# Re-dividing the eight PSUM banks between the attention scores, the value accumulator and the shared ring of units and items

A Trainium2 kernel in raw Bass, reviewed for correctness before it was run.

## The reference

~~~python
import numpy as np
import jax
import jax.numpy as jnp
def _softmax(x, axis=-1):
    return jax.nn.softmax(x, axis=axis)
def _gelu(x):
    return jax.nn.gelu(x, approximate=True)
def _silu(x):
    return jax.nn.silu(x)
def _sigmoid(x):
    return jax.nn.sigmoid(x)
def _layernorm(x, axis=-1, eps=1e-05):
    m = jnp.mean(x, axis=axis, keepdims=True)
    v = jnp.var(x, axis=axis, keepdims=True)
    return (x - m) / jnp.sqrt(v + eps)
def _scatter_add(tgt, idx, src, axis=0):
    return tgt.at[idx].add(src)
def _segment_sum(src, seg, n):
    return jax.ops.segment_sum(src, seg, n)
kernel_name = 'mk_seq_preln_d1_jaxref_r4_0fe826'
def setup_inputs(seed: int=0):
    np.random.seed(seed)
    _w = jnp.asarray
    def _L0_attn_setup():
        import jax, jax.numpy as jnp
        import numpy as np
        N_HEADS = 16
        key = jax.random.key(seed)
        ks = jax.random.split(key, 6)
        B, C, E = (2, 512, 256)
        s = 1.0 / np.sqrt(E)
        return {'x': jax.random.normal(ks[0], (B, C, E), jnp.float32), 'Wq': jax.random.normal(ks[1], (E, E), jnp.float32) * s, 'Wk': jax.random.normal(ks[2], (E, E), jnp.float32) * s, 'Wv': jax.random.normal(ks[3], (E, E), jnp.float32) * s, 'Wo': jax.random.normal(ks[4], (E, E), jnp.float32) * s, 'bo': jnp.zeros((E,), jnp.float32)}
    _L0_attn_in = _L0_attn_setup()
    def _L0_ffn_setup():
        import jax, jax.numpy as jnp
        import numpy as np
        BLOCK_SIZE = 32
        FP6_E2M3_MAX = 7.5
        def _build_fp6_e2m3_grid():
            vals = set()
            for bits in range(64):
                s = bits >> 5 & 1
                e = bits >> 3 & 3
                m = bits & 7
                v = m / 8.0 if e == 0 else (1.0 + m / 8.0) * 2.0 ** (e - 1)
                vals.add(-v if s else v)
            return np.array(sorted(vals), dtype=np.float32)
        _GRID = jnp.asarray(_build_fp6_e2m3_grid())
        def _nearest_on_grid(x, grid):
            idx = jnp.clip(jnp.searchsorted(grid, x), 0, grid.shape[0] - 1)
            idx_lo = jnp.maximum(idx - 1, 0)
            v_hi = grid[idx]
            v_lo = grid[idx_lo]
            return jnp.where(jnp.abs(x - v_lo) <= jnp.abs(x - v_hi), v_lo, v_hi)
        def _mx_quantize(t, eps=1e-30):
            rows, K = t.shape
            blocks = t.reshape(rows, K // BLOCK_SIZE, BLOCK_SIZE)
            scales = jnp.maximum(jnp.max(jnp.abs(blocks), axis=-1) / FP6_E2M3_MAX, eps)
            q = _nearest_on_grid(blocks / scales[..., None], _GRID)
            return (q, scales)
        key = jax.random.key(seed)
        k1, k2, k3 = jax.random.split(key, 3)
        x = jax.random.normal(k1, (8, 2048, 256), dtype=jnp.float32)
        weight = jax.random.normal(k2, (256, 256), dtype=jnp.float32) * 0.02
        bias = jax.random.normal(k3, (256,), dtype=jnp.float32) * 0.02
        return {'x': x, 'weight': weight, 'bias': bias}
    _L0_ffn_in = _L0_ffn_setup()
    _d = {'L0_attn_x': _L0_attn_in['x'], 'L0_attn_Wq': _L0_attn_in['Wq'], 'L0_attn_Wk': _L0_attn_in['Wk'], 'L0_attn_Wv': _L0_attn_in['Wv'], 'L0_attn_Wo': _L0_attn_in['Wo'], 'L0_attn_bo': _L0_attn_in['bo'], 'L0_ffn_weight': _L0_ffn_in['weight'], 'L0_ffn_bias': _L0_ffn_in['bias']}
    _x0 = _d['L0_attn_x']
    _d['L0_attn_x'] = jax.random.normal(jax.random.fold_in(jax.random.key(seed), 1), (4, 2048, 256), dtype=_x0.dtype)
    del _x0
    return _d
def reference(L0_attn_x, L0_attn_Wq, L0_attn_Wk, L0_attn_Wv, L0_attn_Wo, L0_attn_bo, L0_ffn_weight, L0_ffn_bias):
    def _L0_attn_ref(x, Wq, Wk, Wv, Wo, bo):
        import jax, jax.numpy as jnp
        import numpy as np
        N_HEADS = 16
        B, C, E = x.shape
        H = N_HEADS
        D = E // H
        q = (x @ Wq).reshape(B, C, H, D).transpose(0, 2, 1, 3)
        k = (x @ Wk).reshape(B, C, H, D).transpose(0, 2, 1, 3)
        v = (x @ Wv).reshape(B, C, H, D).transpose(0, 2, 1, 3)
        scores = jnp.einsum('bhqd,bhkd->bhqk', q, k)
        causal = jnp.tril(jnp.ones((C, C), dtype=bool))
        scores = jnp.where(causal, scores, -jnp.inf)
        attn = jax.nn.softmax(scores / jnp.sqrt(jnp.float32(E)), axis=-1)
        ctx = jnp.einsum('bhqk,bhkd->bhqd', attn, v)
        ctx = ctx.transpose(0, 2, 1, 3).reshape(B, C, E)
        return ctx @ Wo + bo
    def _L0_ffn_ref(x, weight, bias):
        import jax, jax.numpy as jnp
        import numpy as np
        BLOCK_SIZE = 32
        FP6_E2M3_MAX = 7.5
        def _build_fp6_e2m3_grid():
            vals = set()
            for bits in range(64):
                s = bits >> 5 & 1
                e = bits >> 3 & 3
                m = bits & 7
                v = m / 8.0 if e == 0 else (1.0 + m / 8.0) * 2.0 ** (e - 1)
                vals.add(-v if s else v)
            return np.array(sorted(vals), dtype=np.float32)
        _GRID = jnp.asarray(_build_fp6_e2m3_grid())
        def _nearest_on_grid(x, grid):
            idx = jnp.clip(jnp.searchsorted(grid, x), 0, grid.shape[0] - 1)
            idx_lo = jnp.maximum(idx - 1, 0)
            v_hi = grid[idx]
            v_lo = grid[idx_lo]
            return jnp.where(jnp.abs(x - v_lo) <= jnp.abs(x - v_hi), v_lo, v_hi)
        def _mx_quantize(t, eps=1e-30):
            rows, K = t.shape
            blocks = t.reshape(rows, K // BLOCK_SIZE, BLOCK_SIZE)
            scales = jnp.maximum(jnp.max(jnp.abs(blocks), axis=-1) / FP6_E2M3_MAX, eps)
            q = _nearest_on_grid(blocks / scales[..., None], _GRID)
            return (q, scales)
        batch_shape = x.shape[:-1]
        in_features = x.shape[-1]
        x2 = x.astype(jnp.float32).reshape(-1, in_features)
        w2 = weight.astype(jnp.float32)
        xq, xs = _mx_quantize(x2)
        wq, ws = _mx_quantize(w2)
        xd = (xq * xs[..., None]).reshape(x2.shape)
        wd = (wq * ws[..., None]).reshape(w2.shape)
        out = xd @ wd.T + bias
        return out.reshape(*batch_shape, -1)
    x = L0_attn_x
    x = x + _L0_attn_ref(_layernorm(x, axis=-1), L0_attn_Wq, L0_attn_Wk, L0_attn_Wv, L0_attn_Wo, L0_attn_bo)
    x = x + _L0_ffn_ref(_layernorm(x, axis=-1), L0_ffn_weight, L0_ffn_bias)
    return x
_drawn_inputs = setup_inputs
def setup_inputs(seed=0):
    import zlib
    import numpy as np
    out = dict(_drawn_inputs(seed))
    spreads = {'L0_attn_bo': (0.0, 0.1)}
    factors = {'L0_ffn_bias': 2.938}
    for name, (base, spread) in spreads.items():
        noise = np.random.default_rng([zlib.crc32(name.encode()), seed]).standard_normal(out[name].shape)
        drawn = base * np.exp(spread * noise) if base else spread * noise
        out[name] = jnp.asarray(drawn.astype(out[name].dtype))
    for name, factor in factors.items():
        out[name] = (out[name] * factor).astype(out[name].dtype)
    return out
~~~

## The kernel before

This version passed the check below.

Parts that the change does not touch are left out, as marked.

~~~python
import concourse.bass as bass
from concourse import mybir
from contextlib import ExitStack
F32 = mybir.dt.float32
BF16 = mybir.dt.bfloat16
I32 = mybir.dt.int32
ALU = mybir.AluOpType
ACT = mybir.ActivationFunctionType
AX = mybir.AxisListType
P = 128
B, C, E = 4, 2048, 256
H, D = 16, 16
HG = 4
NG = B * H // HG
CHUNK = 512
NCH = B * C // CHUNK
TILES = CHUNK // P
QC = C // CHUNK
KB = C // P
EH = E // P
LEVELS = 3
ROWS = 6 * D
VW = D + 1
SCALE = 1.0 / float(E) ** 0.5
EPS = 1e-5
MASKED = -1e38
BLOCK = 32
FP6_MAX = 7.5
MIN_SCALE = 1e-30
ROUND = 1.5 * 2.0 ** 20
EXPONENT = 0x7F800000
# ... lines 32 to 38 left out
NK = NG * QC
QCS = [k % QC for k in range(NK)]
SIZES = [TILES * (qc + 1) for qc in QCS]
FIRSTS = [sum(SIZES[:k]) for k in range(NK)]
STEPS = [(k, kb) for k in range(NK) for kb in key_blocks(QCS[k])]
NS = len(STEPS)
DIAGONAL = [s for s, (k, kb) in enumerate(STEPS) if kb >= TILES * QCS[k]]
DIAGONAL_NO = {s: n for n, s in enumerate(DIAGONAL)}
GROUP_STEPS = NS // NG
NPROBS = 4
UNITS, UNIT_STEPS = [], []
for k in range(NK):
    for t in range(TILES * QCS[k], TILES * (QCS[k] + 1)):
        for c in range(QCS[k] + 1):
            j = t % TILES
            heads = 1 if c < QCS[k] or j > 1 else 4 // (j + 1)
            UNIT_STEPS.append([len(UNITS) + i for i in range(HG // heads)])
            UNITS += [(k, t, c, i * heads, heads) for i in range(HG // heads)]
UNITS_DONE = [sum(1 for u in UNITS if u[0] <= k) for k in range(NK)]
def unit_width(n):
    k, t, c, first, heads = UNITS[n]
    return CHUNK if c < QCS[k] else (t % TILES + 1) * P
PRO = 19
MAX_LEAD = 21
SLOTS = range(-PRO, NS + 200)
# ... lines 64 to 71 left out
UNITS_AT = {p: [n for m in range(max_steps_until(p - 1) if p > -PRO else 0, max_steps_until(p))
                for n in UNIT_STEPS[m]] for p in SLOTS}
MAX_DONE = [min(p for p in SLOTS if max_steps_until(p) >= FIRSTS[k] + SIZES[k]) for k in range(NK)]
AT, FILLED = {}, {}
# ... lines 76 to 155 left out
    for a in range(2):
        p = (vector(p, 0.6, "quick_divide", n, a) if quick else pool(p + gap * (1 - a), 1.3, "divide", n, a))
    p = vector(p + gap, 0.75, "exponent", n)
    p = vector(p, 0.75, "shift_high", n)
    p = vector(p, 0.75, "shift_low", n)
    q = p
    for a in range(2):
        q = pool(q + gap * (1 - a), 1.35, "odd", n, a)
        q = pool(q, 1.35, "odd_back", n, a)
    for a in range(2):
        if quick:
            p = vector(p, 0.6, "quick_even", n, a)
            p = vector(p, 0.6, "quick_even_back", n, a)
        else:
            q = pool(q, 1.35, "even", n, a)
            q = pool(q, 1.35, "even_back", n, a)
    p = max(p, q)
    for a in range(2):
        p = vector(p + gap * (1 - a), 0.6, "grid", n, a)
    for a in range(2):
        p = pool(p + gap * (1 - a), 1.3, "dequantise", n, a)
    p += 1
    for e in range(EH):
        p = item(p, 0.45, "turn_xd", n, e)
    p += 2 - quick
    for a in range(2):
        p = item(p, 1.95, "feed", n, a)
        spend("vector", p + 1, 0.7)
    sync(p + 2, "store_out", n)
    return p + 2
for k in range(NK):
    p = vector(MAX_DONE[k], 0.3, "maximum", k)
    p = pool(p + 1, 0.9, "split_max", k)
    p = item(p + 1, 0.15, "turn_max", k)
    sync(p + 1, "load_max", k)
    assert p + 3 <= FIRSTS[k] or k < 1, (k, p, FIRSTS[k])
    done_at = FIRSTS[k] + SIZES[k] + 1
    p = item(done_at + 1, 0.45, "turn_acc", k)
    spend("vector", p + 1, 0.7)
    sync(p + 2, "store_ctx", k)
PROJECTED = {}
for n in range(QC):
    PROJECTED[n] = place_project(n, -PRO + 3 * n)
OUT_AT, DONE_AT = {}, {}
for b in range(B):
    if b + 1 < B:
        for c in range(QC):
            n = QC * (b + 1) + c
            PROJECTED[n] = place_project(n, 160 * b + 4 + 30 * c)
            assert PROJECTED[n] + 3 < 160 * b + 138 + 6 * c, (n, PROJECTED[n])
    for c in range(QC):
        n = QC * b + c
        k = (QC * (b + 1) - 1) * QC + c
        ready = FIRSTS[k] + SIZES[k] + 6
        free = DONE_AT[n - 1 if n <= NCH - QC else n - 2] + 1 if n else 0
        if late(n) and c == 1:
            free = OUT_AT[n - 1] + 4
        OUT_AT[n] = max(ready, free)
        DONE_AT[n] = place_output(n, OUT_AT[n])
for g in range(NG):
    for c in range(QC):
        p = max(GROUP_STEPS * (g - 1) + 2 + 3 * c, -PRO)
        n = QC * (g // QC) + c
        p = max(p, PROJECTED[n] + 1)
        sync(p, "load_rows", g, c)
        sync(max(p, GROUP_STEPS * (g - 1) + 5 + 3 * c), "load_values", g, c)
vector(-PRO + 4, 3.0, "weights", 0)
vector(-PRO + 6, 3.0, "weights", 1)
item(-PRO + 10, 0.5, "turn_weights")
SLOTS = range(-PRO, max(p for kind, p in AT) + 3)
SCORE_BANKS, ACC_BANK, RING_BANKS = [0, 1, 2], 3, [4, 5, 6, 7]
RING = len(RING_BANKS)
ITEM_KINDS = ("turn_max", "turn_acc", "turn_x", "project", "project_v", "turn_weights", "turn_ctx", "attend", "turn_xd",
              "feed")
BY_SCALAR = ("turn_x", "project", "project_v", "turn_max", "turn_ctx", "turn_xd")
def share(things, slot, slots):
    return things[slot * len(things) // slots:(slot + 1) * len(things) // slots]
USES = []
UNIT_USE, ITEM_USE, ITEM_NO = {}, {}, {}
n_scalar = n_vector = 0
for p in SLOTS:
    for n in UNITS_AT.get(p, []):
        UNIT_USE[n] = len(USES)
        USES.append(("unit", n + 1))
    for kind in ITEM_KINDS:
        for which in at(kind, p):
            what = (kind, *which)
            ITEM_USE[what] = len(USES)
            if kind in BY_SCALAR:
                n_scalar += 1
                ITEM_NO[what] = n_scalar
                USES.append(("scalar", n_scalar))
            else:
                n_vector += 1
                ITEM_NO[what] = n_vector
                USES.append(("vector", n_vector))
def out_set(n):
    return n % 2 if late(n) else 0
def before_in_set(n):
    same = [m for m in range(n) if out_set(m) == out_set(n)]
    return (same[-1] if same else None), len(same)
def layer_kernel(nc, x, wq, wk, wv, wo, bo, wf, bf, out):
    qk_scratch = nc.dram_tensor("qk_scratch", [2, LEVELS, E, B * C], BF16, kind="Internal").ap()
    v_scratch = nc.dram_tensor("v_scratch", [B, QC, H // HG, P, TILES * HG * VW], F32, kind="Internal").ap()
    ctx_scratch = nc.dram_tensor("ctx_scratch", [B, QC, H // HG, P, TILES * HG * D], F32, kind="Internal").ap()
    x_dram = x.rearrange("b (n j p) e -> (b n) p j e", p=P, j=TILES)
    out_dram = out.rearrange("b (n j p) e -> (b n) p j e", p=P, j=TILES)
    with ExitStack() as stack:
        def sbuf(name, shape, dt=F32):
            return stack.enter_context(nc.sbuf_tensor(name, [P] + shape, dt))
        def sem(name):
            return stack.enter_context(nc.semaphore(name))
        ident = sbuf("ident", [P])
        identb = sbuf("identb", [P], BF16)
        maskb = sbuf("maskb", [P], BF16)
        zerob = sbuf("zerob", [CHUNK], BF16)
        onesb = sbuf("onesb", [P], BF16)
        half_power = sbuf("half_power", [TILES])
        w_q = sbuf("w_q", [EH, E])
        w_k = sbuf("w_k", [EH, E])
        w_v = sbuf("w_v", [EH, E])
        w_o = sbuf("w_o", [EH, E])
        w_f = sbuf("w_f", [EH, E])
        w_fT = sbuf("w_fT", [EH, E])
        bias_in = [sbuf(f"bias_in{i}", [E]) for i in range(2)]
        bias_part = sbuf("bias_part", [LEVELS, E], BF16)
        bias_sum = sbuf("bias_sum", [E])
        bias_rows = [sbuf(f"bias_rows{i}", [E], BF16) for i in range(2)]
        k_rows = [sbuf(f"k_rows{u}", [HG, C], BF16) for u in range(2)]
        q_rows = [sbuf(f"q_rows{u}", [QC, HG, CHUNK], BF16) for u in range(2)]
        v_in = [sbuf(f"v_in{u}", [KB, HG * VW]) for u in range(2)]
        probs = [sbuf(f"probs{u}", [HG, CHUNK]) for u in range(NPROBS)]
        acc_sb = sbuf("acc_sb", [CHUNK])
        max_parts = [sbuf(f"max_parts{u}", [HG, TILES, QC]) for u in range(2)]
        neg_rest = [sbuf(f"neg_rest{u}", [HG * TILES]) for u in range(2)]
        neg_max = [sbuf(f"neg_max{u}", [LEVELS, HG * TILES], BF16) for u in range(2)]
        max_rows = [sbuf(f"max_rows{u}", [P], BF16) for u in range(2)]
        inv_den = sbuf("inv_den", [TILES, HG])
        ctx_out = [sbuf(f"ctx_out{u}", [TILES, HG, D]) for u in range(2)]
        stats = sbuf("stats", [TILES, 6])
        moments = sbuf("moments", [TILES, 2])
        inv_dev = sbuf("inv_dev", [TILES])
        shop = [sbuf("shop", [2 * TILES * E + 2 * EH * CHUNK + 2 * CHUNK + LEVELS * CHUNK
                              + 2 * H // HG * TILES * HG * VW]),
                sbuf("out_shop", [8 * TILES * E])]
# ... lines 301 to 305 left out
        x_in = [view(0, TILES * E).rearrange("p (j e) -> p j e", j=TILES) for u in range(2)]
        xnT = [view(0, EH * CHUNK).rearrange("p (e n) -> p e n", e=EH) for u in range(2)]
        proj = [view(0, CHUNK) for u in range(2)]
        parts = [view(0, LEVELS * CHUNK // 2).bitcast(BF16).rearrange("p (l n) -> p l n", l=LEVELS) for u in range(2)]
        v_out = [view(0, H // HG * TILES * HG * VW).rearrange("p (g j h d) -> p g j h d", g=H // HG, j=TILES, h=HG)
                 for u in range(2)]
        ctx_in, outT, x_mid, grid_in, shift_hi, shift_lo, odd_sum, grid = ([None] * 2 for i in range(8))
        for w in range(2):
            taken[0] = 0
            s = 1 - w
            ctx_in[w] = view(s, TILES * E).rearrange("p (j e) -> p j e", j=TILES)
            outT[w] = view(s, EH * CHUNK).rearrange("p (e n) -> p e n", e=EH)
            x_mid[w] = view(s, TILES * E).rearrange("p (j e) -> p j e", j=TILES)
            grid_in[w], shift_hi[w], shift_lo[w], odd_sum[w], grid[w] = (view(s, TILES * E) for i in range(5))
        NB = TILES * E // BLOCK
        HALF = TILES * E // 2
# ... lines 322 to 327 left out
        psum = stack.enter_context(nc.psum_tensor("psum", [P, 8, CHUNK], F32))
        bank = [psum[:, i, :] for i in range(8)]
        acc_bank = bank[ACC_BANK]
        def ring_bank(use):
            return bank[RING_BANKS[use % RING]]
        consts_ready = sem("consts_ready")
        const_step = sem("const_step")
# ... lines 335 to 360 left out
        scores_ready = sem("scores_ready")
        probs_ready = sem("probs_ready")
        probs_masked = sem("probs_masked")
        values_done = sem("values_done")
# ... lines 365 to 381 left out
        NW = 5
        N_WEIGHTS = NW * 16 + 2 * LEVELS * 16
        def wait(eng, semaphore, value):
            if value > 0:
                eng.wait_ge(semaphore, value)
        def emptied(eng, use):
            if use >= RING:
                by, count = USES[use - RING]
                if by == "unit":
                    eng.wait_ge(unit_used, count)
# ... lines 392 to 395 left out
        K_STACK = ((0, 3, 0, 1), (3, 2, 0, 1), (5, 1, 0, 1))
        Q_STACK = ((0, 3, 0, 0), (3, 2, 1, 0), (5, 1, 2, 0))
        @block.sync
        def _(sp):
# ... lines 400 to 410 left out
            def store_qk(r):
                n, m = divmod(r, 4)
                sp.wait_ge(low_ready, r + 1)
                sp.dma_start(qk_scratch[m // 2, :, (m % 2) * P:(m % 2 + 1) * P, n * CHUNK:(n + 1) * CHUNK]
                             .rearrange("l p n -> p l n"), parts[r % 2]).then_inc(qk_stored[r % 2], 16)
            def store_v(n):
# ... lines 417 to 420 left out
            def load_rows(g, c):
# ... lines 422 to 424 left out
                if g >= 2:
                    sp.wait_ge(scores_ready, (g - 1) * GROUP_STEPS * HG)
                tokens, head_row = n * CHUNK, (g % QC) * HG * D
                for which, rows, stack_ in ((0, q_rows, Q_STACK), (1, k_rows, K_STACK)):
                    for first, count, part, step in stack_:
                        for r in range(count):
                            src = qk_scratch[which, part + step * r, head_row:head_row + HG * D, tokens:tokens + CHUNK]
                            dst = rows[u][(first + r) * D:(first + r + 1) * D]
                            dst = dst[:, :, c * CHUNK:(c + 1) * CHUNK] if which else dst[:, c, :, :]
                            sp.dma_start(dst, src.rearrange("(h r) n -> r h n", h=HG)).then_inc(kq_loaded[u][c], 16)
            def load_values(g, c):
# ... lines 436 to 455 left out
            def load_out(n):
# ... lines 457 to 467 left out
                for g in range(H // HG):
                    sp.dma_start(ctx_in[w][:, :, g * HG * D:(g + 1) * HG * D],
                                 ctx_scratch[b, c, g].rearrange("p (j n) -> p j n", j=TILES)
                                 ).then_inc(ctx_loaded[w], 16)
                wait(sp, y_stored[w], 16 * times)
                sp.dma_start(x_mid[w], x_dram[n]).then_inc(x_again[w], 16)
            def store_out(n):
# ... lines 475 to 501 left out
        def _(pool):
# ... lines 503 to 518 left out
            def mask(s):
                k, kb = STEPS[s]
                j = kb - TILES * QCS[k]
                pool.wait_ge(probs_ready, (s + 1) * HG)
                tri = probs[s % NPROBS][:, :, j * P:(j + 1) * P]
                nc.gpsimd.affine_select(out=tri, in_=tri, compare_op=ALU.is_ge, fill=0.0, base=0,
                                        pattern=[[0, HG], [1, P]], channel_multiplier=-1).then_inc(probs_masked, 1)
# ... lines 526 to 528 left out
            def deviation(n):
                pool.wait_ge(moments_ready, n + 1)
                wait(pool, xn_ready, 2 * n)
                inverse_deviation(inv_dev[:, :], moments[:, :, 1]).then_inc(deviation_ready, 1)
            def normal(n, a):
# ... lines 534 to 538 left out
            def split(r):
                v = r % 2
                pool.wait_ge(scalar_emptied, ITEM_NO["project", r // 4, r % 4])
                wait(pool, qk_stored[v], 16 * (r // 2))
                link(nc.gpsimd.tensor_copy(parts[v][:, 0, :], proj[v]))
                nc.gpsimd.tensor_tensor(out=proj[v], in0=proj[v], in1=parts[v][:, 0, :], op=ALU.subtract
# ... lines 545 to 592 left out
                w = out_set(n)
                before, times = before_in_set(n)
                pool.wait_ge(shifts_ready, n + 1)
                if before is not None:
                    pool.wait_ge(grid_ready, 2 * before + 2)
                link(nc.gpsimd.tensor_tensor(out=half(odd_sum[w], a), in0=half(grid_in[w], a), in1=half(shift_hi[w], a),
                                             op=ALU.add))
            def odd_back(n, a):
                w = out_set(n)
                nc.gpsimd.tensor_tensor(out=half(odd_sum[w], a), in0=half(odd_sum[w], a), in1=half(shift_hi[w], a),
                                        op=ALU.subtract).then_inc(odd_ready, 1)
            def even(n, a):
                w = out_set(n)
                before, times = before_in_set(n)
                pool.wait_ge(shifts_ready, n + 1)
                if before is not None:
                    pool.wait_ge(for_scalar, ITEM_NO["turn_xd", before, EH - 1])
                link(nc.gpsimd.tensor_tensor(out=half(grid[w], a), in0=half(grid_in[w], a), in1=half(shift_lo[w], a),
                                             op=ALU.add))
            def even_back(n, a):
                w = out_set(n)
                nc.gpsimd.tensor_tensor(out=half(grid[w], a), in0=half(grid[w], a), in1=half(shift_lo[w], a),
                                        op=ALU.subtract).then_inc(even_ready, 1)
            def dequantise(n, a):
                w = out_set(n)
                pool.wait_ge(grid_ready, 2 * n + a + 1)
                nc.gpsimd.tensor_tensor(out=blocks(grid[w], a), in0=blocks(grid[w], a),
                                        in1=per_block(block_scale[w], a), op=ALU.mult).then_inc(xd_ready, 1)
            for u in range(2):
                nc.gpsimd.memset(k_rows[u][ROWS:ROWS + LEVELS, :, :], 1.0).then_inc(rows_of_ones, 1)
                pool.wait_ge(rows_of_ones, u + 1)
            for p in SLOTS:
                if p - 1 in DIAGONAL_NO:
                    mask(p - 1)
                for k, in at("split_max", p):
                    split_max(k)
                for n, in at("deviation", p):
                    deviation(n)
                for n, a in at("normal", p):
                    normal(n, a)
                for r, in at("split", p):
                    split(r)
                for r, in at("split_low", p):
                    split_low(r)
                for n, in at("deviation2", p):
                    deviation2(n)
                for n, a in at("normal2", p):
                    normal2(n, a)
                for n, a in at("divide", p):
                    divide(n, a)
                for n, a in at("odd", p):
                    odd(n, a)
                for n, a in at("odd_back", p):
                    odd_back(n, a)
                for n, a in at("even", p):
                    even(n, a)
                for n, a in at("even_back", p):
                    even_back(n, a)
                for n, a in at("dequantise", p):
                    dequantise(n, a)
        @block.scalar
        def _(act):
            act.wait_ge(zeros_ready, 1)
            def probabilities(s, h):
                k, kb = STEPS[s]
                a = max(kb - TILES * QCS[k], 0) * P
                n = s * HG + h
                if h == 0:
                    wait(act, values_done, s - NPROBS + 1)
                act.wait_ge(scores_ready, n + 1)
                nc.scalar.activation(probs[s % NPROBS][:, h, a:CHUNK], bank[SCORE_BANKS[n % 3]][:, a:CHUNK], ACT.Exp,
                                     scale=SCALE).then_inc(probs_ready, 1)
            def copy_acc(k):
                act.wait_ge(values_done, FIRSTS[k] + SIZES[k])
                if k:
                    act.wait_ge(for_vector, ITEM_NO["turn_acc", k - 1])
                nc.scalar.copy(acc_sb[:, :], acc_bank).then_inc(acc_copied, 1)
            def take_turned_max(k):
                act.wait_ge(for_scalar, ITEM_NO["turn_max", k])
                wait(act, row_loaded[k % 2], 48 * (k // 2))
                nc.scalar.copy(max_rows[k % 2][0:LEVELS * HG * TILES, :],
                               ring_bank(ITEM_USE["turn_max", k])[0:LEVELS * HG * TILES, :].bitcast(BF16)[:, 0:P]
                               ).then_inc(scalar_emptied, 1)
            def take_turned_x(n, e):
                act.wait_ge(for_scalar, ITEM_NO["turn_x", n, e])
                nc.scalar.copy(xnT[n % 2][:, e, :], ring_bank(ITEM_USE["turn_x", n, e])).then_inc(scalar_emptied, 1)
            def take_projected(n, m):
                r = 4 * n + m
                act.wait_ge(for_scalar, ITEM_NO["project", n, m])
                wait(act, low_ready, r - 1)
                nc.scalar.copy(proj[r % 2], ring_bank(ITEM_USE["project", n, m])).then_inc(scalar_emptied, 1)
            def take_projected_v(n, j):
                act.wait_ge(for_scalar, ITEM_NO["project_v", n, j])
                wait(act, v_stored[n % 2], 16 * (n // 2))
                nc.scalar.copy(v_out[n % 2][:, :, 2 * j:2 * j + 2, :, 0:D],
                               ring_bank(ITEM_USE["project_v", n, j])
                               .rearrange("p (j g h d) -> p g j h d", j=2, g=H // HG, h=HG)
                               ).then_inc(scalar_emptied, 1)
            def take_turned_ctx(n, e):
                w = out_set(n)
                before, times = before_in_set(n)
                act.wait_ge(for_scalar, ITEM_NO["turn_ctx", n, e])
                if before is not None:
                    act.wait_ge(for_vector, ITEM_NO["feed", before, 1])
                nc.scalar.copy(outT[w][:, e, :], ring_bank(ITEM_USE["turn_ctx", n, e])).then_inc(scalar_emptied, 1)
            def take_turned_xd(n, e):
                act.wait_ge(for_scalar, ITEM_NO["turn_xd", n, e])
                act.wait_ge(for_vector, ITEM_NO["attend", n, 1])
                nc.scalar.copy(outT[out_set(n)][:, e, :], ring_bank(ITEM_USE["turn_xd", n, e])
                               ).then_inc(scalar_emptied, 1)
            def take_items(p):
                for k, in at("turn_max", p):
                    take_turned_max(k)
                for n, e in at("turn_x", p):
                    take_turned_x(n, e)
                for n, m in at("project", p):
                    take_projected(n, m)
                for n, j in at("project_v", p):
                    take_projected_v(n, j)
                for n, e in at("turn_ctx", p):
                    take_turned_ctx(n, e)
                for n, e in at("turn_xd", p):
                    take_turned_xd(n, e)
            for p in SLOTS:
                if p == 0:
                    act.wait_ge(wf_ready, 1)
                for h in range(HG):
                    if 0 <= p < NS:
                        probabilities(p, h)
                    if h == 0:
                        take_items(p - 1)
                for k in range(NK):
                    if p == FIRSTS[k] + SIZES[k] + 1:
                        copy_acc(k)
        @block.vector
        def _(dve):
            for u in range(2):
                nc.vector.memset(v_out[u][:, :, :, :, D:VW], 1.0)
            for u in range(2):
                nc.vector.memset(bias_rows[u][:, :], 0.0)
            nc.vector.memset(onesb[:, :], 1.0)
# ... lines 734 to 739 left out
            WB = EH * E // BLOCK
            wf_flat = w_f[:, :, :].rearrange("p e n -> p (e n)")
            w_lo, w_hi, w_even, w_odd = (probs[0][:, h, :] for h in range(HG))
            def split_bias():
                dve.wait_ge(weights_loaded, N_WEIGHTS)
                dve.wait_ge(consts_ready, 1)
                dve.wait_ge(zeros_ready, 1)
                L = slice(0, LEVELS)
# ... lines 748 to 787 left out
            def maximum(k):
                dve.wait_ge(unit_used, UNITS_DONE[k])
                wait(dve, neg_ready, k - 1)
                nc.vector.tensor_reduce(neg_rest[k % 2][:, :].rearrange("p (h t) -> p h t", h=HG),
                                        max_parts[k % 2][:, :, :, 0:QCS[k] + 1], AX.X, ALU.max, negate=True
                                        ).then_inc(max_ready, 1)
            def normalise(k):
# ... lines 795 to 797 left out
                dve.wait_ge(den_inverted, k + 1)
                wait(dve, ctx_stored[k % 2], 16 * (k // 2))
                nc.vector.tensor_tensor(out=ctx_out[k % 2][:, :, :, :], in0=turned[:, :, :, 0:D],
                                        in1=inv_den[:, :, :, None].broadcast_to([P, TILES, HG, D]),
# ... lines 802 to 828 left out
            def moments_of(n):
                wait(dve, xn_ready, 2 * n)
                for j in range(TILES):
                    ins = nc.vector.bn_aggr(moments[:, j, :], stats[:, j, :])
# ... lines 833 to 839 left out
            def quick_split(r):
                v = r % 2
                dve.wait_ge(scalar_emptied, ITEM_NO["project", r // 4, r % 4])
                wait(dve, qk_stored[v], 16 * (r // 2))
                link(nc.vector.tensor_copy(parts[v][:, 0, :], proj[v]))
                nc.vector.tensor_tensor(out=proj[v], in0=proj[v], in1=parts[v][:, 0, :], op=ALU.subtract
# ... lines 846 to 944 left out
                for n, a in at("quick_normal2", p):
                    quick_normal2(n, a)
                for n, a in at("block_max", p):
                    largest_of_blocks(n, a)
                for n, in at("scale", p):
                    scales(n)
                for n, a in at("quick_divide", p):
                    quick_divide(n, a)
                for n, in at("exponent", p):
                    exponent(n)
                for n, in at("shift_high", p):
                    shift_high(n)
                for n, in at("shift_low", p):
                    shift_low(n)
                for n, a in at("quick_even", p):
                    quick_even(n, a)
                for n, a in at("quick_even_back", p):
                    quick_even_back(n, a)
                for n, a in at("grid", p):
                    lower(n, a)
            for p in SLOTS:
                units = UNITS_AT.get(p, [])
                for i in range(4):
                    for n in share(units, i, 4):
                        take_unit(n)
                    if i == 0:
                        take_items(p - 1)
                    if i == (1 if p >= 0 else 3):
                        projection_work(p)
                    if i == 2:
                        output_work(p)
                for k, in at("maximum", p):
                    maximum(k)
                for step, in at("weights", p):
                    if step == 0:
                        split_bias()
                        scale_weights()
                    else:
                        round_weights()
        @block.tensor
        def _(pe):
            pe.wait_ge(consts_ready, 1)
            pe.wait_ge(weights_loaded, N_WEIGHTS)
            pe.wait_ge(zeros_ready, 1)
            nc.tensor.matmul(acc_bank, zerob[:, 0:P], zerob[:, :], start=True, stop=True)
            def unit(n):
                k, t, c, first, heads = UNITS[n]
                g, qc = divmod(k, QC)
                u, width = g % 2, unit_width(n)
                if n == UNITS_DONE[k - 1] * (k > 0):
                    pe.wait_ge(kq_loaded[u][qc], 192 * (g // 2 + 1))
                emptied(pe, UNIT_USE[n])
                dst = ring_bank(UNIT_USE[n])
                for i in range(heads):
                    ins = nc.tensor.matmul(dst[:, i * width:(i + 1) * width],
                                           q_rows[u][0:ROWS, qc, first + i, t % TILES * P:(t % TILES + 1) * P],
                                           k_rows[u][0:ROWS, first + i, c * CHUNK:c * CHUNK + width],
                                           start=True, stop=c < qc)
                    if c == qc:
                        ins = nc.tensor.matmul(dst[:, (i + 1) * width - P:(i + 1) * width], identb[:, :], maskb[:, :],
                                               start=False, stop=True)
                ins.then_inc(unit_ready, 1)
            def scores(s, h):
                k, kb = STEPS[s]
                g, qc = divmod(k, QC)
                u, a, n = g % 2, max(kb - TILES * qc, 0) * P, s * HG + h
                if s == FIRSTS[k] and h == 0:
                    pe.wait_ge(row_loaded[k % 2], 48 * (k // 2 + 1))
                    if k == 0:
                        pe.wait_ge(rows_of_ones, 2)
                wait(pe, probs_ready, n - 2)
                nc.tensor.matmul(bank[SCORE_BANKS[n % 3]][:, a:CHUNK],
                                 k_rows[u][0:ROWS + LEVELS, h, kb * P:(kb + 1) * P],
                                 q_rows[u][0:ROWS + LEVELS, qc, h, a:CHUNK],
                                 start=True, stop=True).then_inc(scores_ready, 1)
            def values(s):
                k, kb = STEPS[s]
                g, qc = divmod(k, QC)
                u, a = g % 2, max(kb - TILES * qc, 0) * P
                if s in DIAGONAL_NO:
                    pe.wait_ge(probs_masked, DIAGONAL_NO[s] + 1)
                else:
                    pe.wait_ge(probs_ready, (s + 1) * HG)
                if s == FIRSTS[k]:
                    pe.wait_ge(v_loaded[u][qc], 16 * (g // 2 + 1))
                    wait(pe, acc_copied, k)
                for h in range(HG):
                    ins = nc.tensor.matmul(psum[32 * h:32 * h + VW, ACC_BANK, a:CHUNK],
                                           v_in[u][:, kb, h * VW:(h + 1) * VW], probs[s % NPROBS][:, h, a:CHUNK],
                                           start=s == FIRSTS[k], stop=s == FIRSTS[k] + SIZES[k] - 1)
                ins.then_inc(values_done, 1)
            def turn_max(k):
                pe.wait_ge(neg_ready, k + 1)
                use = ITEM_USE["turn_max", k]
                emptied(pe, use)
                nc.tensor.transpose(ring_bank(use)[0:LEVELS * HG * TILES, :].bitcast(BF16)[:, 0:P],
                                    neg_max[k % 2][:, :, :].rearrange("p l n -> p (l n)"), identb[:, :]
                                    ).then_inc(for_scalar, 1)
            def turn_acc(k):
                pe.wait_ge(acc_copied, k + 1)
                use = ITEM_USE["turn_acc", k]
                emptied(pe, use)
                for j in range(TILES):
                    ins = nc.tensor.transpose(ring_bank(use)[:, j * P:(j + 1) * P], acc_sb[:, j * P:(j + 1) * P],
                                              ident[:, :])
                ins.then_inc(for_vector, 1)
            def turn_tiles(use, t, e):
                emptied(pe, use)
                for j in range(TILES):
                    ins = nc.tensor.transpose(ring_bank(use)[:, j * P:(j + 1) * P], t[:, j, e * P:(e + 1) * P],
                                              ident[:, :])
                ins.then_inc(for_scalar, 1)
            def project(n, m):
                pe.wait_ge(scalar_emptied, ITEM_NO["turn_x", n, EH - 1])
                use = ITEM_USE["project", n, m]
                emptied(pe, use)
                w = (w_q, w_k)[m // 2]
                for e in range(EH):
                    ins = nc.tensor.matmul(ring_bank(use), w[:, e, (m % 2) * P:(m % 2 + 1) * P], xnT[n % 2][:, e, :],
                                           start=e == 0, stop=e == EH - 1)
                ins.then_inc(for_scalar, 1)
            def linear(use, tiles, xT, w, start):
                for j, t in enumerate(tiles):
                    for e in range(EH):
                        ins = nc.tensor.matmul(ring_bank(use)[:, j * E:(j + 1) * E], xT[:, e, t * P:(t + 1) * P],
                                               w[:, e, :], start=start and e == 0,
                                               stop=e == EH - 1 and (start or j == 1))
                return ins
            def project_v(n, j):
                pe.wait_ge(scalar_emptied, ITEM_NO["turn_x", n, EH - 1])
                use = ITEM_USE["project_v", n, j]
                emptied(pe, use)
                linear(use, (2 * j, 2 * j + 1), xnT[n % 2], w_v, True).then_inc(for_scalar, 1)
            def turn_weights():
                pe.wait_ge(wf_ready, 1)
                use = ITEM_USE["turn_weights",]
                emptied(pe, use)
                for o in range(EH):
                    for e in range(EH):
                        ins = nc.tensor.transpose(ring_bank(use)[:, e * E + o * P:e * E + (o + 1) * P],
                                                  w_f[:, o, e * P:(e + 1) * P], ident[:, :])
                ins.then_inc(for_vector, 1)
            def bias(use, i):
                nc.tensor.matmul(ring_bank(use), onesb[:, :], bias_rows[i][:, None, :].broadcast_to([P, 2, E]),
                                 start=True, stop=False)
            def attend(n, a):
# ... lines 1091 to 1139 left out
_INS = ["L0_attn_x", "L0_attn_Wq", "L0_attn_Wk", "L0_attn_Wv", "L0_attn_Wo", "L0_attn_bo", "L0_ffn_weight",
        "L0_ffn_bias"]
def kernel(**inputs):
# ... lines 1143 to 1148 left out
    for name in _INS:
        a = np.ascontiguousarray(inputs[name])
        arrays[f"in_{name}"] = a
        args.append(nc.dram_tensor(f"in_{name}", a.shape, mb.dt.from_np(a.dtype), kind="ExternalInput").ap())
    out = nc.dram_tensor("out", (B, C, E), F32, kind="ExternalOutput").ap()
# ... lines 1154 to 1157 left out
~~~

## The change

The change gives the score matmuls four PSUM banks instead of three, so each of a step's four heads has its own bank and TensorE can run one head further ahead of ScalarE's Exp. The accumulator moves to bank 4, and the ring shared by max units and projection, transpose and output items shrinks to banks 5, 6 and 7. The score bank index and the reuse wait are now derived from `NSCORE`, and the ring's index and reuse wait already follow `RING`.

~~~diff
--- before.py
+++ after.py
@@ -222,10 +222,10 @@
 vector(-PRO + 4, 3.0, "weights", 0)
 vector(-PRO + 6, 3.0, "weights", 1)
 item(-PRO + 10, 0.5, "turn_weights")
 SLOTS = range(-PRO, max(p for kind, p in AT) + 3)
-SCORE_BANKS, ACC_BANK, RING_BANKS = [0, 1, 2], 3, [4, 5, 6, 7]
-RING = len(RING_BANKS)
+SCORE_BANKS, ACC_BANK, RING_BANKS = [0, 1, 2, 3], 4, [5, 6, 7]
+NSCORE, RING = len(SCORE_BANKS), len(RING_BANKS)
 ITEM_KINDS = ("turn_max", "turn_acc", "turn_x", "project", "project_v", "turn_weights", "turn_ctx", "attend", "turn_xd",
               "feed")
 BY_SCALAR = ("turn_x", "project", "project_v", "turn_max", "turn_ctx", "turn_xd")
 def share(things, slot, slots):
@@ -659,9 +659,9 @@
                 n = s * HG + h
                 if h == 0:
                     wait(act, values_done, s - NPROBS + 1)
                 act.wait_ge(scores_ready, n + 1)
-                nc.scalar.activation(probs[s % NPROBS][:, h, a:CHUNK], bank[SCORE_BANKS[n % 3]][:, a:CHUNK], ACT.Exp,
+                nc.scalar.activation(probs[s % NPROBS][:, h, a:CHUNK], bank[SCORE_BANKS[n % NSCORE]][:, a:CHUNK], ACT.Exp,
                                      scale=SCALE).then_inc(probs_ready, 1)
             def copy_acc(k):
                 act.wait_ge(values_done, FIRSTS[k] + SIZES[k])
                 if k:
@@ -1011,10 +1011,10 @@
                 if s == FIRSTS[k] and h == 0:
                     pe.wait_ge(row_loaded[k % 2], 48 * (k // 2 + 1))
                     if k == 0:
                         pe.wait_ge(rows_of_ones, 2)
-                wait(pe, probs_ready, n - 2)
-                nc.tensor.matmul(bank[SCORE_BANKS[n % 3]][:, a:CHUNK],
+                wait(pe, probs_ready, n - NSCORE + 1)
+                nc.tensor.matmul(bank[SCORE_BANKS[n % NSCORE]][:, a:CHUNK],
                                  k_rows[u][0:ROWS + LEVELS, h, kb * P:(kb + 1) * P],
                                  q_rows[u][0:ROWS + LEVELS, qc, h, a:CHUNK],
                                  start=True, stop=True).then_inc(scores_ready, 1)
             def values(s):
~~~

## The check

The check is the build for the chip, then a run in the instruction-level simulator with its race detector on. The run must end, and the outputs must be finite and agree with the reference within bounds. The ways it can end:

A. it passes
B. a data race: two accesses to the same memory (SBUF, PSUM or DRAM) that nothing orders, a PSUM bank conflict among them
C. a semaphore race: a wait that different increments can meet, or an increment or clear that is not ordered with a wait and can change what the wait sees
D. deadlock or hang: instructions wait on each other for ever, whether the build finds the cycle, the simulator stops, or the run times out
E. NaN or inf turns up in an output or on the way
F. wrong values: finite, but they differ from the reference by more than the check allows
G. a read of memory that was never written or still holds another tile's data, or an access out of bounds
H. the build refuses the kernel: no space, an operand or instruction that the hardware rules do not allow, or a check of the builder such as low-precision accumulation
I. the chip stops the program with an error

## The review, before the run

**Score banks: safe.** `scores` writes `bank[SCORE_BANKS[n % NSCORE]]` and `probabilities` reads the same index after `act.wait_ge(scores_ready, n + 1)`. Score n reuses the bank of score n-4, whose Exp is the (n-3)th increment of `probs_ready`. `wait(pe, probs_ready, n - NSCORE + 1)` asks for n-3, which is exact. For n of 0 to 3 no wait is needed.

**Accumulator: safe.** The opening zero matmul, `copy_acc` and `values` all go through `ACC_BANK` or `acc_bank`. Reuse is still ordered by `wait(pe, acc_copied, k)`. Banks 0-3, 4 and 5-7 are disjoint and number eight.

**SBUF side: safe.** `probs` reuse is held by `wait(act, values_done, s - NPROBS + 1)`, and row reloads by `scores_ready`. Neither depended on the old three-bank wait. `xnT`, `outT`, `acc_sb` and `proj` carry their own waits.

**Ring data: no race seen.** `ring_bank` uses `use % RING` and `emptied` waits on `USES[use - RING]`, so each write follows the consumer of the same bank's last tenant. `unit_used` and the item counts rise in program order. Shapes, dtypes, start flags and arithmetic are unchanged.

**Ring progress: the doubtful place.** `USES` orders each slot as units(p), then items(p). VectorE does not consume in that order. In slot p it runs `share(units, 0, 4)` first, and only then `take_items(p - 1)`. With the usual four units it must receive unit 0 of slot p before it empties any VectorE item of slot p-1.

Let unit 0 of slot p have use U, and let slot p-1 hold m items at U-m to U-1.

- With four banks, unit 0 waits for U-4. With m = 3 that is the last unit of slot p-1, already taken, so there is no cycle.
- With three banks, unit 0 waits for U-3. With m = 3 that is the first item of slot p-1.
- If that first item is `turn_acc`, VectorE must empty it. VectorE is waiting for unit 0, and TensorE holds unit 0 back until the item is emptied. That is a cycle.

In general, with j units in the first share, a hang needs 4-j or fewer ring places from the first VectorE item to the end of its slot. A slot of eight units needs only a VectorE item followed by one more.

ScalarE has a similar lag: it takes items(p-1) after `probabilities(p, 0)`. Four items in one slot would make the fourth wait for the first. If items end TensorE's slot, the first cannot be emptied before the next slot's score is issued. The old ring needed five items for this.

**Can three items meet?** `turn_acc` is placed first, at 0.45, in 64 of 640 slots. `turn_xd` is placed as a pair with no step between (`p = item(p, 0.45, "turn_xd", n, e)`). `turn_x` and `turn_ctx` also come two to a chunk and look alike. A `turn_acc` and a pair cost 1.35, while `feed` alone costs 1.95, so a time limit that admits `feed` may admit all three. There are some forty such pairs, and `turn_acc` occupies about a tenth of the slots, so a meeting is likely if the packing permits it. `ITEM_KINDS` puts `turn_acc` ahead of the pair.

Nothing shown in the planner mentions `RING`. The placement was only proven with four banks, and this diff does not re-plan it. The body of `item` and TensorE's slot loop are left out. A limit of two items per slot would close the suspicion.

The prologue adds a smaller risk. `projection_work` runs after all units when p < 0, and `take_projected` waits on `low_ready`. A shorter ring ties units to those items sooner.

The place deserving least trust is `emptied` with `RING = 3` against VectorE's late `take_items(p - 1)`.

Chances: A 44%, B 3%, C 1%, D 48%, E 1%, F 1%, G 1%, H 1%, I 0%.

Forecast: D

## The result

The version deadlocked.

~~~text
DeadlockException: Deadlock detected!
simulate(): machine quiescent with 22 timeline(s) still parked — deadlock:
  core 0 I-12764: parked on SemWait { wait: SyncWait { sync_type: semaphore, id: 142, ant_name: Some("unit_ready"), wait_mode: sem_ge_imm, wait_value: Some(681), wait_reg: None }, receive_overhead_ns: 7 }
  core 0 I-12766: parked on DeviceAcquire { device: Engine { engine: DVE, component: WAIT_STAGE }, role: OTHER, parts: DeviceParts { mask: 65535, mode: 0 } }
  core 0 I-12768: parked on DeviceAcquire { device: Engine { engine: DVE, component: WAIT_STAGE }, role: OTHER, parts: DeviceParts { mask: 65535, mode: 0 } }
  core 0 I-21809: parked on DeviceAcquire { device: Engine { engine: PE, component: WAIT_STAGE }, role: OTHER, parts: DeviceParts { mask: 65535, mode: 0 } }
  core 0 I-21809: parked on SemWait { wait: SyncWait { sync_type: semaphore, id: 112, ant_name: Some("vector_emptied"), wait_mode: sem_ge_imm, wait_value: Some(23), wait_reg: None }, receive_overhead_ns: 29 }
  core 0 I-21810: parked on DeviceAcquire { device: Engine { engine: PE, component: WAIT_STAGE }, role: OTHER, parts: DeviceParts { mask: 65535, mode: 0 } }
  core 0 I-21812: parked on DeviceAcquire { device: Engine { engine: PE, component: WAIT_STAGE }, role: OTHER, parts: DeviceParts { mask: 65535, mode: 0 } }
  core 0 I-21814: parked on DeviceAcquire { device: Engine { engine: PE, component: WAIT_STAGE }, role: OTHER, parts: DeviceParts { mask: 65535, mode: 0 } }
  core 0 I-21815: parked on DeviceAcquire { device: Engine { engine: PE, component: WAIT_STAGE }, role: OTHER, parts: DeviceParts { mask: 65535, mode: 0 } }
  core 0 I-21818: parked on DeviceAcquire { device: Engine { engine: PE, component: WAIT_STAGE }, role: OTHER, parts: DeviceParts { mask: 65535, mode: 0 } }
  core 0 I-2590: parked on SemWait { wait: SyncWait { sync_type: semaphore, id: 147, ant_name: Some("probs_ready"), wait_mode: sem_ge_imm, wait_value: Some(708), wait_reg: None }, receive_overhead_ns: 35 }
  core 0 I-2592: parked on DeviceAcquire { device: Engine { engine: Pool, component: WAIT_STAGE }, role: OTHER, parts: DeviceParts { mask: 65535, mode: 0 } }
  core 0 I-2594: parked on DeviceAcquire { device: Engine { engine: Pool, component: WAIT_STAGE }, role: OTHER, parts: DeviceParts { mask: 65535, mode: 0 } }
  core 0 I-6124: parked on SemWait { wait: SyncWait { sync_type: semaphore, id: 146, ant_name: Some("scores_ready"), wait_mode: sem_ge_imm, wait_value: Some(702), wait_reg: None }, receive_overhead_ns: 8 }
[cut]
~~~

## The repair

A later version passed the same check. Against the failing version:

~~~diff
--- before.py
+++ after.py
@@ -711,22 +711,22 @@
                     take_projected_v(n, j)
                 for n, e in at("turn_ctx", p):
                     take_turned_ctx(n, e)
                 for n, e in at("turn_xd", p):
                     take_turned_xd(n, e)
             for p in SLOTS:
                 if p == 0:
                     act.wait_ge(wf_ready, 1)
                 for h in range(HG):
+                    if h == 0:
+                        take_items(p - 1)
                     if 0 <= p < NS:
                         probabilities(p, h)
-                    if h == 0:
-                        take_items(p - 1)
                 for k in range(NK):
                     if p == FIRSTS[k] + SIZES[k] + 1:
                         copy_acc(k)
         @block.vector
         def _(dve):
             for u in range(2):
                 nc.vector.memset(v_out[u][:, :, :, :, D:VW], 1.0)
             for u in range(2):
                 nc.vector.memset(bias_rows[u][:, :], 0.0)
@@ -958,23 +958,22 @@
                     shift_low(n)
                 for n, a in at("quick_even", p):
                     quick_even(n, a)
                 for n, a in at("quick_even_back", p):
                     quick_even_back(n, a)
                 for n, a in at("grid", p):
                     lower(n, a)
             for p in SLOTS:
                 units = UNITS_AT.get(p, [])
+                take_items(p - 1)
                 for i in range(4):
                     for n in share(units, i, 4):
                         take_unit(n)
-                    if i == 0:
-                        take_items(p - 1)
                     if i == (1 if p >= 0 else 3):
                         projection_work(p)
                     if i == 2:
                         output_work(p)
                 for k, in at("maximum", p):
                     maximum(k)
                 for step, in at("weights", p):
                     if step == 0:
                         split_bias()
~~~

## Which parts matter

Each of these was run through the same check:

- only the part of the repair at lines 720 to 723 (from `if 0 <= p < NS:`) of the failing version: deadlocked, as before
- only the part of the repair at lines 967 to 967 (from `for i in range(4):`) of the failing version: failed with a data race ("RaceCondition: Single-core race (core 0) / WRITE(w_fT) without proper synchronization with prior op WRITE(w_fT) which is DVE instruction #106, but this WRITE is only synchronized with DVE instructions through #104. / Prior Instruction I-11116 : DVE TensorCopy wait:S[for_vector]>=1 out=[dt.float32@w_fT_set:[[512, 128], [1, 512]]] in=[dt.float32@psum_set+2560:[[4096, 128], [1, 512]]]  update:S[vector_emptied]++1")
- only the part of the repair at lines 970 to 971 (from `if i == 0:`) of the failing version: deadlocked, as before
- the repair without its part at lines 720 to 723 (from `if 0 <= p < NS:`) of the failing version: passed the check
- the repair without its part at lines 967 to 967 (from `for i in range(4):`) of the failing version: deadlocked, as before
- the repair without its part at lines 970 to 971 (from `if i == 0:`) of the failing version: failed with a data race ("RaceCondition: Single-core race (core 0) / WRITE(w_fT) without proper synchronization with prior op WRITE(w_fT) which is DVE instruction #106, but this WRITE is only synchronized with DVE instructions through #104. / Prior Instruction I-11116 : DVE TensorCopy wait:S[for_vector]>=1 out=[dt.float32@w_fT_set:[[512, 128], [1, 512]]] in=[dt.float32@psum_set+2560:[[4096, 128], [1, 512]]]  update:S[vector_emptied]++1")

## Why

**The cause.** `RING_BANKS` goes from four banks to three. VectorE receives ring tenants in an order that three banks cannot hold. `USES` gives ring places to the units of a slot first, then to its items. In slot p, VectorE runs `for n in share(units, i, 4): take_unit(n)` with i = 0, and only then `if i == 0: take_items(p - 1)`. The items of slot p-1 therefore come earlier in the ring but are emptied later.

**The arithmetic.** Let the first unit of slot p have use U, the first share hold j units, and a VectorE item of slot p-1 have use U-d. With j at least 1, VectorE needs every use up to U+j-1 filled before it empties U-d. `emptied` holds use U-d+RING until U-d is emptied. With j at least 1, the engines block each other when U-d+RING is at most U+j-1, that is when d+j ≥ RING+1. Four banks need d+j ≥ 5 and three need only 4. The earlier version passed, so its schedule did not meet the larger sum.

**The message.**
- VectorE is parked on `unit_ready` at 681, the unit with index 680.
- TensorE is parked on `vector_emptied` at 23, so its next ring place still holds VectorE item 23.

If TensorE issues in `USES` order (its slot loop is left out), item 23 precedes unit 680 in the ring, so it belongs to an earlier slot. Items two or more slots back have already been taken. Item 23 therefore lies in the slot just before unit 680's, and VectorE is in its first share.

In VectorE's code, the `take_unit` wait stands before the `take_items` that would empty item 23. In TensorE's code, the blocked ring use stands at or before unit 680. VectorE thus waits for TensorE's unit, and TensorE waits for VectorE's later emptying.

The other two engines in the printed part of the message are victims. ScalarE waits for `scores_ready` at 702, which is score 701, step 175, head 1. It has already passed `take_items(174)` in that slot. GpSimd waits for `probs_ready` at 708, which is step 176.

**The repair.** It calls `take_items(p - 1)` ahead of the unit shares in VectorE's loop (line 967) and removes the late call (lines 970 to 971). VectorE then empties units and items in ring order from slot to slot, so no unit of slot p stands before an item of slot p-1. No wait is dropped, so this is a cure.

The runs show that these two parts belong together.
- The repair without the ScalarE part passed.
- Line 967 alone, or the repair without lines 970 to 971, leaves both calls and takes every VectorE item twice. The reported race on `w_fT`, a second write against an earlier TensorCopy, fits that duplication and is not a fault of the original change.
- Lines 970 to 971 alone, or the repair without line 967, leave no call, so VectorE items are never emptied and the kernel deadlocks.
- The ScalarE part at lines 720 to 723 alone still deadlocked. It makes ScalarE take the items of slot p-1 before the first Exp of slot p, but this failure did not need it.

**Not settled.** Which item is number 23, and whether the blocked ring use is unit 680 itself or one before it. `turn_acc` of k = 17 is a candidate. Its earliest slot is 164+8+2 = 174, and 18 `turn_acc`, one `turn_weights` and four `attend` or `feed` make 23, but the placement code is left out. Going back to a four-bank ring with three score banks is the version that passed before.

## On a chip

It would very likely hang on a chip as well: the cycle is made of real semaphore waits in the kernel, and the PSUM page of the Trainium skill says VectorE's queue is strict FIFO and matmuls start and complete in program order, so neither engine can step past its wait. The skill's page on debugging hangs lists an unsatisfiable set of semaphore waits as a kernel-level cause of hangs. This rests on the code and those pages; a run on a chip is not run.

## The review in hindsight

The forecast was right, and so was the mechanism. The deciding step was to set the order in `USES` against VectorE's loop: "In slot p it runs `share(units, 0, 4)` first, and only then `take_items(p - 1)`." The two parked waits, `unit_ready` and `vector_emptied`, are that cycle.

There is a real flaw in the general rule. It says a hang needs "4-j or fewer ring places from the first VectorE item to the end of its slot". The sign is reversed: it needs 4-j or more. With one unit in the first share and two places, unit 0 waits for the use before the item, and nothing blocks.

The claim that "A limit of two items per slot would close the suspicion" also contradicts the review's own case of eight units, where a VectorE item and one more suffice. Working the inequality through from `use - RING` would have shown both.

The guess that a `turn_acc` met a `turn_xd` pair is neither confirmed nor refuted by the runs. The ScalarE lag was a fair suspicion, but the repair passes without that part.

## What to carry to other kernels

When a shared ring of buffers is made smaller, write down the order in which places are given out and the order in which each consumer empties them. If a consumer must receive a later tenant before it empties an earlier one, the ring must be longer than the distance between the two, so recount that distance with the new length. Correct reuse waits do not help here: they are what closes the cycle. Emptying in the order of allocation removed the deadlock in this kernel without giving back a bank.
